# A change to a kernel

A Trainium2 kernel in raw Bass. Each change is traced through the code before it is run; then its result is given, and at the end why.

## The inputs

The reference program's inputs, by name, type and shape:

~~~text
L0_attn_x: float32 [16, 512, 128]
L0_attn_W_in: float32 [128, 512]
L0_attn_W_xp: float32 [256, 129]
L0_attn_W_B: float32 [64, 256]
L0_attn_W_C: float32 [64, 256]
L0_attn_W_out: float32 [256, 128]
L0_attn_D: float32 [256]
L0_attn_A_log: float32 []
L0_ffn_Wg: float32 [8, 128]
L0_ffn_ln_scale: float32 [8, 128]
L0_ffn_ln_bias: float32 [8, 128]
L0_ffn_W1: float32 [8, 128, 32]
L0_ffn_b1: float32 [8, 32]
L0_ffn_W2: float32 [8, 32, 128]
L0_ffn_b2: float32 [8, 128]
L1_attn_Wq: float32 [1024, 128]
L1_attn_Wk: float32 [1024, 128]
L1_attn_Wv: float32 [128, 128]
L1_attn_Wdl: float32 [192, 128]
L1_attn_Wdt: float32 [16, 128]
L1_attn_Wout: float32 [128, 128]
L1_attn_A_log: float32 [16]
L1_attn_dt_bias: float32 [16]
L1_attn_Lp: float32 [16, 12]
L1_attn_ln_g: float32 [128]
L1_attn_ln_b: float32 [128]
L1_ffn_wf: float32 [128, 128]
L1_ffn_uf: float32 [128, 128]
L1_ffn_bf: float32 [128]
L1_ffn_wi: float32 [128, 128]
L1_ffn_ui: float32 [128, 128]
L1_ffn_bi: float32 [128]
L1_ffn_wc: float32 [128, 128]
L1_ffn_uc: float32 [128, 128]
L1_ffn_bc: float32 [128]
L1_ffn_wo: float32 [128, 128]
L1_ffn_uo: float32 [128, 128]
L1_ffn_bo: float32 [128]
L1_ffn_in_c: float32 [128]
~~~

## The kernel

This version passes the check below. Parts that the changes do not touch are left out, as marked.

~~~python
import numpy as np
B, T, D = 16, 512, 128
TILES = T // 128
INNER, STATE = 256, 64
E, HID = 8, 32
H, HS, HD = 16, 64, 8
LEVELS = 10
CHUNK = 32
NODES = 32
EPS = 1e-5
BIG = 1e30
def _weight_columns():
    return {
        "Win": 2 * INNER, "wdelta": 2, "Dskip": 2, "A0": 1, "WgT": 32, "W1": E * HID,
# ... lines 15 to 21 stand in the diff
        "ident": 128, "sel6": 128, "sel7": 128, "sel_last": 128, "left": 128, "right": NODES,
        "diag": CHUNK, "own_chunk": 4, "own_head": 4, "sum_heads": CHUNK,
        "alpha_mask": 4 * 64, "beta_mask": TILES * 5 * H, "rank": E, "expert": E * HID, "b2_part": 3,
    }
def _offsets(columns):
# ... lines 27 to 31 left out
def build(nc, x, weights, consts, out):
# ... lines 33 to 37 left out
    wat, wwidth = _offsets(_weight_columns())
    cat, cwidth = _offsets(_const_columns())
    with ExitStack() as ctx:
        def sb(name, cols, dt=fp32, rows=128):
            return ctx.enter_context(nc.sbuf_tensor(name, [rows, cols], dt))
# ... lines 43 to 46 left out
        kept = wat["WinT"][0]
        W = sb("W", kept)
        K = sb("K", cwidth)
        def w(name, a=0, b=None, rows=128):
            at, width = wat[name]
            t = W if at < kept else gx
            at -= 0 if at < kept else kept
            return t[0:rows, at + a:at + (width if b is None else b)]
        def k(name, a=0, b=None, rows=128):
            at, width = cat[name]
            return K[0:rows, at + a:at + (width if b is None else b)]
        def tile(t, n, width=128):
            return t[:, n * width:(n + 1) * width]
        ident = k("ident")
        MB = sb("MB", INNER)
        MC = sb("MC", INNER)
        Mdelta = sb("Mdelta", 128)
        Gh = sb("Gh", H * 128, fp32r)
        Gl = sb("Gl", H * 128, fp32r)
        GT = sb("GT", H * 128)
        bias_u = sb("bias_u", 2)
        neg_a0 = sb("neg_a0", 1)
        neg_a1 = sb("neg_a1", H)
        expert_b = sb("expert_b", E * HID, bf16, 32)
        b2_b = sb("b2_b", D, bf16, 32)
# ... lines 72 to 112 left out
        beta = sb("beta", TILES * 5 * H)
        gx = sb("gx", H * T)
        pair = sb("pair", TILES * 512)
# ... lines 116 to 125 left out
        cgC, dts = ym[0:16, 0:T], pair[:, 0:10 * 64]
# ... lines 127 to 131 left out
        WQ, WK = w("Wq"), w("Wk")
        FIRST = 6
        end_hx = [tile(t, n, T) for t in (y, gelu, xi) for n in range(2)] + [tile(gx, n, T) for n in range(B - FIRST)]
        end_res = [tile(th, 0, T), tile(th, 1, T), xnT[:, :], xhT[:, :], xn[:, :], xh[:, :]] \
            + [tile(gx, n, T) for n in range(B - FIRST, H)] + [xin[:, :], tile(GT, 0, T), tile(GT, 1, T)] + [res[:, :]]
# ... lines 137 to 143 stand in the diff
            c0_ps c1_ps ch0_ready ch1_ready yd0_ready yd1_ready z0_ps z1_ps th0_ready th1_ready
            sz0_ready sz1_ready y0_ready y1_ready u0_ps u1_ps g0_ready g1_ready out0_ps x1_ready
            st1_ready mv1_ready ln1_ready r1_ready xn1_ready x1T_ps x1T_ready x1Th_ready x1Tl_ready vdw_ps vdw_ready hx_stored
            lam_steps lam_ready dt_in dt_act dt_steps g_ready gT_ps cgC_ready cgT_ps cgt_ready cgc_ps
            lev_diff lev_neg e4_ready alpha_steps beta_ready vp_ready r_ps r_copied m_ps m_copied
# ... lines 149 to 153 left out
        R = {n: sem(n) for n in names}
        def later(i, n=0):
            return not (isinstance(i, int) and i == 0 and n == 0)
# ... lines 157 to 166 left out
            stages(0, 1)
            with eng.Fori(1, B - 1) as i:
                stages(i, i + 1)
            stages(B - 1, None)
            after()
# ... lines 172 to 180 stand in the diff
                src = x[j:j + 1] if isinstance(j, int) else x[bass.ds(j, 1)]
                sp.dma_start(view(xin[:, :], "p (a k d) -> p a k d", a=1, d=D),
                             view(src, "a (k p) d -> p a k d", p=128)).then_inc(R["x_loaded"], 16)
            def row(dram, b):
                return view(dram[b:b + 1] if isinstance(b, int) else dram[bass.ds(b, 1)], "a p n -> p (a n)")
            def store_hx(i):
                sp.wait_ge(R["vdw_ready"], 4 * i + 4)
                sp.dma_start(view(row(hx_dram, i), "p (k d) -> p k d", d=D),
                             view(vdw[:, :], "p (k c) -> p k c", k=TILES)[:, :, 304:432]).then_inc(R["hx_stored"], 16)
            def store_res(i):
# ... lines 191 to 197 stand in the diff
                        store_res(i - 1)
                    store_hx(i)
            def after():
                def load(b):
                    half = R["end_loaded0" if b < FIRST else "end_loaded1"]
                    sp.dma_start(end_hx[b], row(hx_dram, b)).then_inc(half, 16)
                    if b < B - 1:
                        sp.dma_start(end_res[b], row(res_dram, b)).then_inc(half, 16)
                def store(b):
                    sp.wait_ge(R["end_add"], b + 1)
                    sp.dma_start(view(out[b], "(k p) d -> p k d", p=128),
                                 view(end_hx[b], "p (k d) -> p k d", d=D)).then_inc(R["end_stored"], 16)
                sp.wait_ge(R["res_stored"], 16 * (B - 1))
                sp.wait_ge(R["hx_stored"], 16 * B)
                sp.wait_ge(R["x1_ready"], B)
                sp.wait_ge(R["u1_ps"], B)
# ... lines 214 to 217 left out
                sp.wait_ge(R["s_ps"], 4 * B)
# ... lines 219 to 222 left out
                sp.wait_ge(R["end_stored"], 16 * B)
            schedule(sp, stages, before, after)
        @block.tensor
        def _(pe):
            def before():
                pe.wait_ge(R["loaded"], 48)
                for n, half in enumerate(("B", "C")):
                    rows = slice(64 * n, 64 * n + 64)
                    for q in range(2):
                        mm = pe.matmul(P0[n][:, 256 * q:256 * q + 256],
                                       w("WxpT", 128 * q, 128 * q + 128)[rows, :], w("WBC")[rows, :],
                                       start=True, stop=True)
                mm.then_inc(R["setup_ps"], 1)
                for e in range(E):
                    mm = pe.matmul(P1[0][32 * (e % 4):32 * (e % 4) + 32, e // 4:e // 4 + 1],
                                   w("W1", HID * e, HID * e + HID), w("lnb", e, e + 1), start=True, stop=True)
                mm.then_inc(R["setup_ps"], 1)
                for q in range(2):
                    mm = pe.matmul(P1[1][:, 0:128], w("WinT", 128 * q, 128 * q + 128),
                                   spread(w("wdelta", q, q + 1), [128, 128]), start=(q == 0), stop=(q == 1))
                mm.then_inc(R["setup_ps"], 1)
                pe.wait_ge(R["setup_ev"], 2)
                for n in range(2):
                    for q in range(2):
# ... lines 247 to 264 stand in the diff
                elif j == 1:
                    pe.wait_ge(R["g0_ready"], 1)
                pe.wait_ge(R["xn_ready"], j + 1)
                for n in range(TILES):
                    mm = pe.transpose(tile(P0[0], n), tile(xn, n), ident)
                mm.then_inc(R["xnT_ps"], 1)
                if not isinstance(j, int):
                    pe.wait_ge(R["ti_ready"], j - 1)
                elif j == 1:
                    pe.wait_ge(R["g1_ready"], 1)
                pe.wait_ge(R["xh_ready"], j + 1)
                for n in range(TILES):
                    mm = pe.transpose(tile(P0[1], n), tile(xh, n), ident)
                mm.then_inc(R["xhT_ps"], 1)
            def logits(j):
                if not isinstance(j, int):
                    pe.wait_ge(R["tg_ready"], j - 1)
                elif j == 1:
                    pe.wait_ge(R["x1_ready"], 1)
                pe.wait_ge(R["xnT_ready"], j + 1)
                pe.matmul(P0[2][0:32, :], w("WgT"), xnT[:, :], start=True, stop=True).then_inc(R["logit_ps"], 1)
                pe.matmul(P0[0][:, :], Mdelta[:, :], xnT[:, :], start=True, stop=True).then_inc(R["delta_ps"], 1)
            def project(j, bank, free, value, lhs, done):
                pe.wait_ge(R[free], value)
                pe.matmul(P0[bank][:, :], lhs, xnT[:, :], start=True, stop=True).then_inc(R[done], 1)
# ... lines 290 to 303 left out
            def gate_u(j, q):
# ... lines 305 to 309 left out
                pe.matmul(P0[q][:, :], expert_b[0:8, 128 * q:128 * q + 128], mask_b[0:8, :],
                          start=True, stop=False)
                pe.matmul(P0[q][:, :], w("W1", 128 * q, 128 * q + 128), xhT[:, :],
                          start=False, stop=True).then_inc(R[f"u{q}_ps"], 1)
            def out0(j):
# ... lines 315 to 317 left out
                for n in range(TILES):
                    o, t = tile(P0[2], n), slice(128 * n, 128 * n + 128)
                    pe.matmul(o, y[:, t], w("Wout0", 0, D), start=True, stop=False)
                    pe.matmul(o, y[:, 128 * n + T:128 * n + T + 128], w("Wout0", D), start=False, stop=False)
                    pe.matmul(o, gelu[:, t], w("W2", 0, D), start=False, stop=False)
                    pe.matmul(o, gelu[:, 128 * n + T:128 * n + T + 128], w("W2", D), start=False, stop=False)
                    mm = pe.matmul(o, oh_b[0:24, t], b2_b[0:24, :], start=False, stop=True)
                mm.then_inc(R["out0_ps"], 1)
# ... lines 326 to 331 stand in the diff
                mm.then_inc(R["x1T_ps"], 1)
# ... lines 333 to 338 stand in the diff
                        pe.wait_ge(R[free], 4 * j)
                    pe.matmul(P1[(2 + n) % 5][:, 0:VDW], tile(x1T, n), w("Wvdw"), start=True, stop=True)\
                        .then_inc(R["vdw_ps"], 1)
            def heads(i, a, b):
                for h in range(a, b):
                    if h < 4:
                        pe.wait_ge(R["vdw_ready"], 4 * i + h + 1)
                    else:
# ... lines 347 to 352 stand in the diff
            def gates_to_rows(i):
                if later(i):
                    pe.wait_ge(R["ob_ready"], i)
                pe.wait_ge(R["g_ready"], i + 1)
                for n in range(TILES):
                    mm = pe.transpose(P1[1][0:16, 128 * n:128 * n + 128],
                                      dts[:, 576 + 16 * n:576 + 16 * n + 16], ident)
                mm.then_inc(R["gT_ps"], 1)
            def sums_to_tokens(i):
                pe.wait_ge(R["loaded"], 48)
                pe.wait_ge(R["cgC_ready"], i + 1)
                for n in range(TILES):
                    mm = pe.transpose(P1[2][:, 16 * n:16 * n + 16], cgC[:, 128 * n:128 * n + 128], k("ident", 0, 16, 16))
                mm.then_inc(R["cgT_ps"], 1)
# ... lines 367 to 374 left out
            def left_halves(i):
                pe.wait_ge(R["vp_ready"], i + 1)
                for n in range(TILES):
# ... lines 378 to 381 left out
                    bank = P1[(3, 4, 0, 3)[n]]
                    if n == 1:
                        pe.matmul(bank[:, 384:512], tile(xn1, 0), vp[:, 512:640], start=True, stop=False)
                        pe.matmul(bank[:, 384:512], tile(xn1, 1), vp[:, 1024:1152], start=False, stop=True)
                    at = (0, 640, 1152, 1664)[n]
                    cols = 512 if n in (0, 2) else 384
                    pe.matmul(bank[:, 0:cols], tile(xn1, n), vp[:, at:at + cols], start=True, stop=True)\
# ... lines 389 to 394 stand in the diff
                    bank = P1[(4, 0, 3, 4)[g]]
                    for a in range(4):
                        h = 4 * g + a
                        mm = pe.matmul(bank[:, 120 * a:120 * a + 120], tile(GT, h),
                                       view(rs[:, 0:1920], "p (n c) -> p n c", c=128)[:, :, HD * h:HD * h + HD],
                                       start=True, stop=True)
                    mm.then_inc(R["m_ps"], 1)
            def pair_scores(i, n):
# ... lines 403 to 407 left out
                for c in range(4):
                    mm = pe.matmul(P1[1][32 * c:32 * c + 32, :], x1T[:, 128 * n + 32 * c:128 * n + 32 * c + 32],
                                   view(gx[:, :], "p (h t) -> p h t", h=H)[:, :, 128 * n + 32 * c:128 * n + 32 * c + 32],
                                   start=True, stop=True)
                mm.then_inc(R["s_ps"], 1)
# ... lines 413 to 419 left out
            def levels(i, n):
# ... lines 421 to 424 left out
                bank = P1[0]
                for c in range(2):
                    pe.matmul(bank[64 * c:64 * c + 64, 0:128], x1T[:, 128 * n + 64 * c:128 * n + 64 * c + 64],
                              node(4 * n + c), start=True, stop=True)
                full = [4 * n + 2] + [[], [3], [7], [11, 7]][n]
                for a, m in enumerate(full):
                    mm = pe.matmul(bank[:, 128 * (a + 1):128 * (a + 2)], tile(x1T, n), node(m), start=True, stop=True)
                mm.then_inc(R["lev_ps"], 1)
            def chunk_values(i, n):
# ... lines 434 to 438 left out
                for g in range(4):
                    at = 512 * n + 128 * g
                    mm = pe.matmul(tile(P1[3], g), pair[:, at:at + 128], vbd[:, at:at + 128], start=True, stop=True)
                mm.then_inc(R["y1_ps"], 1)
            def chunk_sums(i, n):
# ... lines 444 to 446 left out
                for c in range(4):
                    mm = pe.matmul(P1[4][32 * c:32 * c + 32, 0:128], k("sum_heads"),
                                   view(tile(ym, n % 2, 512), "p (g c v) -> p g c v", g=4, c=4)[:, :, c, :],
                                   start=True, stop=True)
                mm.then_inc(R["y2_ps"], 1)
            def turn_out(i):
                pe.wait_ge(R["w_ready"], 4 * i + 4)
                pe.wait_ge(R["yt_ready"], 4 * i + 4)
                for n in range(TILES):
                    mm = pe.transpose(tile(P1[1], n), tile(yt, n), ident)
                mm.then_inc(R["ytT_ps"], 1)
            def project_out(i):
                pe.wait_ge(R["ytT_ready"], i + 1)
                for n in range(TILES):
                    mm = pe.matmul(tile(P1[1], n), tile(ytT, n), w("WoutT"), start=True, stop=True)
                mm.then_inc(R["wo_ps"], 1)
            def recurrence(i, j, n):
# ... lines 464 to 468 left out
                pe.matmul(P0[n][:, :], w("gates_x", 128 * n, 128 * n + 128), x1T[:, :], start=True, stop=False)
                pe.matmul(P0[n][:, :], w("gates_c", 128 * n, 128 * n + 128), cell[:, :],
                          start=False, stop=True).then_inc(R[done], 1)
            def stages(i, j):
# ... lines 473 to 475 left out
                if i is not None:
                    heads(i, 0, 4)
                if j is not None:
                    turn_x(j)
                if i is not None:
                    heads(i, 4, 6)
                    gates_to_rows(i)
                    heads(i, 6, 7)
                    sums_to_tokens(i)
                    heads(i, 7, 8)
                if j is not None:
                    logits(j)
# ... lines 488 to 493 stand in the diff
                    cell_out()
                if i is not None:
                    heads(i, 12, 14)
                if j is not None:
# ... lines 498 to 503 stand in the diff
                    pair_scores(i, 0)
                    left_halves(i)
                    pair_levels(i, 0)
                    node_matrices(i)
# ... lines 508 to 549 left out
            def cell_out():
                pe.wait_ge(R["c_ready"], B)
                pe.wait_ge(R["tf_ready"], B)
                for n in range(TILES):
                    mm = pe.matmul(tile(P0[0], n), tile(cell, n), w("uo"), start=True, stop=True)
                mm.then_inc(R["cp_ps"], 1)
            schedule(pe, stages, before, lambda: None)
        @block.scalar
        def _(act):
            def logs():
                act.preload_act_table_set("natural_log_exp_and_others")
            def gelus():
# ... lines 562 to 567 stand in the diff
                act.wait_ge(R["setup_ps"], 1)
                for n in range(2):
                    cp = act.activation(tile(xi, n, 512), P0[n][:, :], ACT.Copy)
                cp.then_inc(R["setup_ev"], 1)
                act.wait_ge(R["setup_ps"], 3)
                act.activation(Mdelta[:, :], P1[1][:, 0:128], ACT.Copy).then_inc(R["setup_ev"], 1)
                act.wait_ge(R["setup_ps"], 4)
# ... lines 575 to 589 stand in the diff
                    .then_inc(R["ln0_steps"], 1)
                act.wait_ge(R["ln0_steps"], 2 * j + 1)
                act.activation(sm0[:, 4:8], sm0[:, 0:4], ACT.Exp, scale=-0.5).then_inc(R["r0_ready"], 1)
                act.wait_ge(R["vr_steps"], 2 * j + 2)
                act.activation(sm0[:, 16:20], sm0[:, 12:16], ACT.Ln, bias=EPS).then_inc(R["ln0_steps"], 1)
                act.wait_ge(R["ln0_steps"], 2 * j + 2)
                act.activation(sm0[:, 20:24], sm0[:, 16:20], ACT.Exp, scale=-0.5).then_inc(R["q0_ready"], 1)
            def turned(j):
# ... lines 598 to 600 left out
                act.activation(xnT[:, :], P0[0][:, :], ACT.Copy).then_inc(R["xnT_ready"], 1)
# ... lines 602 to 604 left out
                act.activation(xhT[:, :], P0[1][:, :], ACT.Copy).then_inc(R["xhT_ready"], 1)
            def delta(j):
# ... lines 607 to 609 left out
                act.activation(sp0[:, :], P0[0][:, :], ACT.Abs).then_inc(R["sp0_steps"], 1)
                act.wait_ge(R["sp0_steps"], 3 * j + 1)
                act.activation(sp0[:, :], sp0[:, :], ACT.Exp, scale=-1.0).then_inc(R["sp0_steps"], 1)
                act.wait_ge(R["sp0_steps"], 3 * j + 2)
                act.activation(sp0[:, :], sp0[:, :], ACT.Ln, bias=1.0).then_inc(R["sp0_steps"], 1)
            def decay(j):
                act.wait_ge(R["delta_ready"], j + 1)
                act.activation(decay0[:, :], decay0[:, :], ACT.Exp, scale=neg_a0[:, 0:1]).then_inc(R["decay0_ready"], 1)
            def xi_copy(j):
                if later(j):
                    act.wait_ge(R["yd1_ready"], j)
                for q, bank in ((0, 1), (1, 2)):
                    act.wait_ge(R[f"xi{q}_ps"], j + 1)
                    act.activation(tile(xi, q, T), P0[bank][:, :], ACT.Copy).then_inc(R[f"xi{q}_ready"], 1)
            def gates0(j):
                for q, bank in ((0, 1), (1, 2)):
# ... lines 626 to 628 left out
                    act.activation(tile(th, q, T), P0[bank][:, :], ACT.Tanh, scale=0.5).then_inc(R[f"th{q}_ready"], 1)
                if later(j):
                    act.wait_ge(R["out0_ps"], j)
                for q in range(2):
                    act.wait_ge(R[f"u{q}_ps"], j + 1)
                    act.activation(tile(gelu, q, T), P0[q][:, :], ACT.Gelu, bias=bias_u[:, q:q + 1])\
                        .then_inc(R[f"g{q}_ready"], 1)
            def rstd(i, mv, sm, ready, ln, done):
# ... lines 637 to 640 left out
                act.activation(sm[:, 4:8], sm[:, 0:4], ACT.Exp, scale=-0.5).then_inc(R[done], 1)
            def rstd2(i):
                rstd(i, mv2[:, :], sm2, "mv2_ready", "ln2_ready", "r2_ready")
            def turned1(i):
# ... lines 645 to 648 left out
                act.activation(x1T[:, :], P1[0][:, :], ACT.Copy).then_inc(R["x1T_ready"], 1)
                if later(i):
                    act.wait_ge(R["gx_ps"], 16 * i)
                act.activation(x1Th[:, :], P1[0][:, :], ACT.Copy).then_inc(R["x1Th_ready"], 1)
            def values(i):
# ... lines 654 to 659 left out
                for n in range(TILES):
                    act.wait_ge(R["vdw_ps"], 4 * i + n + 1)
                    act.activation(tile(vdw, n, VDW), P1[(2 + n) % 5][:, 0:VDW], ACT.Copy)\
                        .then_inc(R["vdw_ready"], 1)
            def heads(i, a, b):
                for h in range(a, b):
                    if h == 0:
                        if later(i):
                            act.wait_ge(R["s_ps"], 4 * i)
                    act.wait_ge(R["gx_ps"], 16 * i + h + 1)
                    act.activation(tile(gx, h, T), head_bank(h)[:, :], ACT.Copy).then_inc(R["gx_copied"], 1)
            def gate_logs(i):
# ... lines 672 to 674 left out
                act.activation(dts[:, 128:192], dts[:, 64:128], ACT.Exp, scale=-1.0).then_inc(R["dt_act"], 1)
                act.wait_ge(R["dt_act"], 3 * i + 2)
                act.activation(dts[:, 192:256], dts[:, 128:192], ACT.Ln, bias=1.0).then_inc(R["dt_act"], 1)
            def lam_logs(i):
# ... lines 679 to 689 left out
                act.activation(lam[:, :], lam[:, :], ACT.Exp, scale=-1.0).then_inc(R["lam_steps"], 1)
# ... lines 691 to 695 left out
            def pair_decay(i):
                act.wait_ge(R["diff_ready"], i + 1)
                act.activation(pair[:, :], pair[:, :], ACT.Abs).then_inc(R["diff_abs"], 1)
                act.wait_ge(R["diff_abs"], i + 1)
                act.activation(pair[:, :], pair[:, :], ACT.Exp, scale=-1.0).then_inc(R["decay_ready"], 1)
            def left_halves(i):
# ... lines 702 to 705 left out
                for n in range(TILES):
                    cols = 384 if n == 3 else 512
                    act.wait_ge(R["r_ps"], 4 * i + n + 1)
                    act.activation(rs[:, 512 * n:512 * n + cols], P1[(3, 4, 0, 3)[n]][:, 0:cols], ACT.Copy)\
                        .then_inc(R["r_copied"], 1)
            def node_matrices(i):
                act.wait_ge(R["nodesT_ready"], i + 1)
                for g in range(4):
                    act.wait_ge(R["m_ps"], 4 * i + g + 1)
                    src = view(P1[(4, 0, 3, 4)[g]][:, 0:480], "p (a n e) -> p a n e", a=4, e=HD)
                    dst = view(ms[:, 0:1920], "p (n g a e) -> p g a n e", g=4, a=4, e=HD)[:, g]
                    for a in range(4):
                        cp = act.activation(dst[:, a], src[:, a], ACT.Copy)
                    cp.then_inc(R["m_copied"], 1)
            def project_out(i):
                act.wait_ge(R["ytT_ps"], i + 1)
                act.activation(ytT[:, :], P1[1][:, :], ACT.Copy).then_inc(R["ytT_ready"], 1)
            def recurrence(i, n):
                ps, done = (("f_ps", "tf_ready"), ("i_ps", "ti_ready"), ("g_ps", "tg_ready"))[n]
                act.wait_ge(R[ps], i + 1)
                act.activation((tf, ti, tg)[n][:, :], P0[n][:, :], ACT.Tanh, bias=w("gate_b", n, n + 1),
                               scale=(0.5, 0.5, 1.0)[n]).then_inc(R[done], 1)
            def end_tanh(b):
# ... lines 729 to 735 stand in the diff
                    if j is None:
                        gate_logs(i)
                    heads(i, 0, 2)
                    if j is not None:
                        gate_logs(i)
                    heads(i, 2, 4)
                if j is not None:
                    turned(j)
                if i is not None:
                    heads(i, 4, 6)
# ... lines 746 to 751 left out
                if i is not None:
                    heads(i, 6, 8)
                if j is not None:
                    delta(j)
                if i is not None:
# ... lines 757 to 762 stand in the diff
                    heads(i, 12, 14)
                    if later(i):
# ... lines 765 to 770 stand in the diff
                    left_halves(i)
                    node_matrices(i)
                gelus()
                if j is not None:
                    gates0(j)
# ... lines 776 to 791 left out
                rstd2(B - 1)
                gelus()
                for b in range(FIRST, B):
                    end_tanh(b)
            schedule(act, stages, before, after)
# ... lines 797 to 802 stand in the diff
                def step(ins):
                    steps[0] += 1
                    ins.then_inc(R["folded"], 1)
                    dve.wait_ge(R["folded"], steps[0])
                part, rest = am[:, 0:128], am[:, 128:256]
                step(dve.memset(am[:, 256:384], 0.0))
                for n in range(3):
                    step(dve.tensor_copy(b2_b[:, :], b2 if n == 0 else rest))
                    step(dve.tensor_copy(part, b2_b[:, :]))
                    step(dve.tensor_tensor(rest, b2 if n == 0 else rest, part, ALU.subtract))
# ... lines 813 to 815 left out
                step(dve.tensor_copy(expert_b[:, :], k("expert", rows=32)))
                step(dve.memset(oh[:, :], 0.0))
                step(dve.memset(ones[:, :], 1.0))
                dve.wait_ge(R["setup_ps"], 2)
# ... lines 820 to 822 left out
                dl = w("Wvdw", 128, 288)
                step(dve.tensor_tensor(dl, dl, w("Lp"), ALU.mult))
                step(dve.tensor_scalar(w("Wout0"), w("Wout0"), 0.5, None, ALU.mult))
                step(dve.tensor_scalar(w("gates_c"), w("gates_c"), 0.5, None, ALU.mult))
                step(dve.tensor_scalar(w("gate_b", 0, 2), w("gate_b", 0, 2), 0.5, None, ALU.mult))
# ... lines 828 to 841 stand in the diff
                last.then_inc(R[mv_ready], 1)
            def normalise(dst, src, mv, r):
                for n in range(TILES):
                    last = dve.tensor_scalar(tile(dst, n), tile(src, n), mv[:, 2 * n:2 * n + 1], r[:, n:n + 1],
                                             ALU.subtract, ALU.mult)
                return last
            def norm0(j):
                dve.wait_ge(R["x_loaded"], 16 * (j + 1))
                stats(xin, st0, mv0, "st0_ready", "mv0_ready", j)
                dve.wait_ge(R["r0_ready"], j + 1)
                var, r = view(mv0[:, :], "p (k s) -> p k s", s=2)[:, :, 1], sm0[:, 4:8]
                dve.tensor_tensor(sm0[:, 8:12], var, r, ALU.mult).then_inc(R["vr_steps"], 1)
                if later(j):
                    dve.wait_ge(R["xnT_ps"], j)
                dve.wait_ge(R["vr_steps"], 2 * j + 1)
                dve.tensor_tensor(sm0[:, 12:16], sm0[:, 8:12], r, ALU.mult).then_inc(R["vr_steps"], 1)
                normalise(xn, xin, mv0, r).then_inc(R["xn_ready"], 1)
                dve.wait_ge(R["q0_ready"], j + 1)
                dve.tensor_tensor(sm0[:, 24:28], sm0[:, 20:24], r, ALU.mult).then_inc(R["rr_ready"], 1)
                if later(j):
                    dve.wait_ge(R["xhT_ps"], j)
                dve.wait_ge(R["rr_ready"], j + 1)
                normalise(xh, xin, mv0, sm0[:, 24:28]).then_inc(R["xh_ready"], 1)
            def turn_logits(j):
                dve.wait_ge(R["logit_ps"], j + 1)
                dve.transpose(lgT[:, :], P0[2][0:32, :]).then_inc(R["top1_steps"], 1)
            def top1(j):
# ... lines 869 to 877 left out
                dve.tensor_tensor(val, eq, spread(k("rank", rows=32).unsqueeze(1), [32, 16, E]), ALU.mult)\
# ... lines 879 to 882 left out
                rows = view(oh[:, :], "p (c r e) -> p c r e", c=16, e=E)
                for r in range(3):
                    last = dve.tensor_tensor(rows[:, :, r], val, spread(mx2.unsqueeze(2), [32, 16, E]), ALU.is_equal)
# ... lines 886 to 892 left out
                dve.tensor_scalar(mask_b[:, :], ohT[:, :], 1.0, BIG, ALU.subtract, ALU.mult)\
                    .then_inc(R["top1_steps"], 1)
            def delta(j):
# ... lines 896 to 898 left out
                dve.scalar_tensor_tensor(decay0[:, :], P0[0][:, :], 0.0, sp0[:, :], ALU.max, ALU.add)\
                    .then_inc(R["delta_ready"], 1)
            def scan_inputs(j):
                if later(j):
                    dve.wait_ge(R["out0_ps"], j)
                for q, bank in ((0, 0), (1, 1)):
                    dve.wait_ge(R[f"b{q}_ps"], j + 1)
                    dve.wait_ge(R[f"xi{q}_ready"], j + 1)
                    dve.tensor_tensor(tile(y, q, T), P0[bank][:, :], tile(xi, q, T), ALU.mult)\
                        .then_inc(R[f"bx{q}_ready"], 1)
            def scans(j):
# ... lines 910 to 914 left out
                for q, bank in ((0, 2), (1, 0)):
                    dve.wait_ge(R[f"c{q}_ps"], j + 1)
                    dve.wait_ge(R[f"h{q}_ready"], j + 1)
                    dve.tensor_tensor(tile(y, q, T), P0[bank][:, :], tile(y, q, T), ALU.mult)\
                        .then_inc(R[f"ch{q}_ready"], 1)
            def gate0(j, q):
                dve.wait_ge(R[f"th{q}_ready"], j + 1)
                dve.scalar_tensor_tensor(tile(th, q, T), tile(th, q, T), 1.0, P0[1 + q][:, :], ALU.add, ALU.mult)\
# ... lines 923 to 927 left out
            def sum0(j):
# ... lines 929 to 931 left out
                dve.tensor_tensor(x1[:, :], P0[2][:, :], xin[:, :], ALU.add).then_inc(R["x1_ready"], 1)
# ... lines 933 to 940 left out
            def gate_inputs(i):
                c = lambda n: dts[:, 64 * n:64 * n + 64]
                heads = lambda ap: view(ap, "p (k h) -> p k h", k=TILES)
# ... lines 944 to 946 left out
                dve.tensor_tensor(heads(c(0)), view(vdw[:, :], "p (k c) -> p k c", k=TILES)[:, :, 288:304],
                                  spread(w("dtb").unsqueeze(1), [128, TILES, H]), ALU.add).then_inc(R["dt_in"], 1)
            def gates1(i):
                c = lambda n: dts[:, 64 * n:64 * n + 64]
                heads = lambda ap: view(ap, "p (k h) -> p k h", k=TILES)
                dve.wait_ge(R["dt_act"], 3 * i + 2)
                dve.tensor_scalar(c(4), c(2), 1.0, 1.0, ALU.add, ALU.subtract).then_inc(R["dt_steps"], 1)
# ... lines 954 to 966 left out
                dve.tensor_tensor(heads(c(9)), heads(c(8)), spread(neg_a1[:, :].unsqueeze(1), [128, TILES, H]), ALU.mult)\
# ... lines 968 to 1002 left out
            def level_factors(i):
                dve.wait_ge(R["cgc_ps"], i + 1)
                P = P1[2]
                dve.tensor_tensor(view(lev[:, 0:128], "p (a m) -> p a m", a=2), view(P[:, 64:192], "p (a m) -> p a m", a=2),
                                  spread(cgt[:, :].unsqueeze(1), [128, 2, 64]), ALU.subtract)
                dve.tensor_tensor(view(lev[:, 128:192], "p (a b h) -> p a b h", a=2, b=2),
                                  spread(view(P[:, 192:224], "p (a h) -> p a h", a=2).unsqueeze(2), [128, 2, 2, H]),
                                  view(cgt[:, :], "p (a b h) -> p a b h", a=2, b=2), ALU.subtract)
                dve.tensor_tensor(view(lev[:, 192:256], "p (a h) -> p a h", a=TILES),
                                  spread(P[:, 224:240].unsqueeze(1), [128, TILES, H]),
                                  view(cgt[:, :], "p (a h) -> p a h", a=TILES), ALU.subtract).then_inc(R["lev_diff"], 1)
# ... lines 1014 to 1016 left out
            def level_weights(i):
# ... lines 1018 to 1029 left out
                dve.tensor_tensor(bt[:, :, 0:2], spread(e[:, :, 0:1], [128, TILES, 2, H]), bm[:, :, 0:2], ALU.mult)
                dve.tensor_tensor(bt[:, :, 2:5], e[:, :, 1:4], bm[:, :, 2:5], ALU.mult).then_inc(R["beta_ready"], 1)
            def token_rows(i):
# ... lines 1033 to 1035 left out
                dve.transpose(view(pair[:, :], "p (m t) -> p m t", t=CHUNK), spread(cgt[:, :].unsqueeze(2), [128, 64, CHUNK]))\
                    .then_inc(R["cgrow_ready"], 1)
            def pair_weights(i, n):
# ... lines 1039 to 1041 left out
                dve.tensor_tensor(tile(pair, n, 512), tile(pair, n, 512), P1[2][:, :], ALU.mult)\
# ... lines 1043 to 1046 left out
                dve.tensor_tensor(tile(pair, n, 512), tile(pair, n, 512), tile(self_lam, n, 512), ALU.add)\
# ... lines 1048 to 1050 left out
                dve.tensor_tensor(tile(pair, n, 512), tile(pair, n, 512), P1[1][:, :], ALU.mult)\
                    .then_inc(R["w_ready"], 1)
            def level_sum(i, n):
# ... lines 1054 to 1056 left out
                for at, level, count in runs:
                    o = view(lv[:, 128 * at:128 * (at + count)], "p (l h e) -> p l h e", l=count, e=HD)
                    p = view(P1[0][:, 128 * at:128 * (at + count)], "p (l h e) -> p l h e", l=count, e=HD)
                    last = dve.tensor_tensor(o, p, spread(al[:, level:level + count].unsqueeze(3), [128, count, H, HD]),
# ... lines 1061 to 1103 left out
            def cell_out():
                dve.wait_ge(R["cp_ps"], 1)
                dve.wait_ge(R["res_init"], B)
                dve.tensor_tensor(view(c_out[:, :], "p (k d) -> p k d", d=D), view(P0[0][:, :], "p (k d) -> p k d", d=D),
                                  spread(w("bo").unsqueeze(1), [128, TILES, D]), ALU.add).then_inc(R["cp_ready"], 1)
            def end_add(b):
                dve.wait_ge(R["end_tanh"], b + 1)
                if b == B - 1:
# ... lines 1112 to 1120 stand in the diff
                        attention_out(i - 1)
                    gate_inputs(i)
                    if later(i) and j is not None:
                        recurrence(i - 1)
                    gates1(i)
# ... lines 1126 to 1168 left out
                if j is not None:
                    gate0(j, 1)
                if i is not None:
                    own_heads(i, 2)
                    pair_weights(i, 3)
# ... lines 1174 to 1179 stand in the diff
                else:
                    sum0(j)
                    norm1(j)
                if i is not None:
                    own_heads(i, 3)
# ... lines 1185 to 1197 left out
        def _(pool):
            def residual(j):
# ... lines 1200 to 1202 left out
                pool.tensor_tensor(view(res[:, :], "p (k d) -> p k d", d=D), view(x1[:, :], "p (k d) -> p k d", d=D),
                                   spread(w("lnbias").unsqueeze(1), [128, TILES, D]), ALU.add).then_inc(R["res_init"], 1)
            def low_part(i):
                pool.wait_ge(R["loaded"], 48)
                pool.wait_ge(R["x1Th_ready"], i + 1)
                pool.tensor_tensor(x1Tl[:, :], x1T[:, :], x1Th[:, :], ALU.subtract).then_inc(R["x1Tl_ready"], 1)
# ... lines 1209 to 1235 left out
            def pair_differences(i):
                pool.wait_ge(R["loaded"], 48)
                pool.wait_ge(R["cgrow_ready"], i + 1)
                pw = view(pair[:, :], "p (m t) -> p m t", t=CHUNK)
                pool.tensor_tensor(pw, pw, spread(cgt[:, :].unsqueeze(2), [128, 64, CHUNK]), ALU.subtract)\
                    .then_inc(R["diff_ready"], 1)
            def level_values(i):
# ... lines 1243 to 1246 left out
                for n, runs in enumerate((((0, 5),), ((0, 3), (4, 1)), ((0, 4),), ((0, 3),))):
                    v = view(vdw[:, VDW * n:VDW * n + 128], "p (h e) -> p h e", e=HD)
                    bt = view(beta[:, 80 * n:80 * n + 80], "p (s h) -> p s h", h=H)
                    for slot, count in runs:
                        last = pool.tensor_tensor(view(vp[:, at:at + 128 * count], "p (s h e) -> p s h e", s=count, e=HD),
                                                  spread(v.unsqueeze(1), [128, count, H, HD]),
                                                  spread(bt[:, slot:slot + count].unsqueeze(3), [128, count, H, HD]),
# ... lines 1254 to 1256 left out
            def keep_skip(i):
                pool.wait_ge(R["loaded"], 48)
# ... lines 1259 to 1261 left out
            def finish(i):
                pool.wait_ge(R["n_ready"], i + 1)
                pool.tensor_tensor(view(skip[:, :], "p (k d) -> p k d", d=D), view(skip[:, :], "p (k d) -> p k d", d=D),
                                   spread(w("lng").unsqueeze(1), [128, TILES, D]), ALU.mult).then_inc(R["ng_ready"], 1)
# ... lines 1266 to 1293 left out
def _columns_of(a, rows=128):
    n = a.shape[0] // rows
    return a.reshape(n, rows, -1).transpose(1, 0, 2).reshape(rows, -1)
# ... lines 1297 to 1302 left out
def _consts():
# ... lines 1304 to 1310 left out
    for level in range(5, 0, -1):
        size = 1 << level
        for m in range(CHUNK // size):
            inside = (q // size == m)
            first = q % size < size // 2
            right[:, at] = inside & ~first
            for chunk in range(4):
                left[32 * chunk + at, :] = inside & first & (c == chunk)
            at += 1
    alpha = np.zeros((128, 4, TILES, H), np.float32)
# ... lines 1321 to 1324 left out
    beta = np.zeros((128, TILES, 5, H), np.float32)
# ... lines 1326 to 1345 left out
    return _pack(_const_columns(), parts)
def kernel(**inputs):
    import numpy as _np
    import concourse.bacc as _bacc
    from concourse import mybir as _mybir
# ... lines 1351 to 1356 stand in the diff
        "A0": rows(a["L0_attn_A_log"]), "WgT": a["L0_ffn_Wg"].T,
        "W1": a["L0_ffn_W1"].transpose(1, 0, 2).reshape(D, -1), "lns": a["L0_ffn_ln_scale"].T,
        "lnb": a["L0_ffn_ln_bias"].T, "b1": _columns_of(a["L0_ffn_b1"].reshape(-1, 1)),
        "Wout0": _columns_of(a["L0_attn_W_out"]), "W2": _columns_of(a["L0_ffn_W2"].reshape(E * HID, D)),
        "b2": _np.concatenate([a["L0_ffn_b2"]] * 3, 0),
        "WinT": _columns_of(a["L0_attn_W_in"][:, :INNER].T), "WxpT": w_xp[:, 1:].T,
        "WBC": _np.concatenate([a["L0_attn_W_B"], a["L0_attn_W_C"]], 0),
        "Wvdw": _np.concatenate([a["L1_attn_Wv"].T,
                                 a["L1_attn_Wdl"].reshape(H, 12, D)[:, :LEVELS].reshape(-1, D).T,
                                 a["L1_attn_Wdt"].T, a["L1_ffn_wo"].T], 1),
        "Lp": rows(a["L1_attn_Lp"][:, :LEVELS]), "dtb": rows(a["L1_attn_dt_bias"]), "A1": rows(a["L1_attn_A_log"]),
        "lng": rows(a["L1_attn_ln_g"]), "lnbias": rows(a["L1_attn_ln_b"]), "WoutT": a["L1_attn_Wout"].T,
        "gates_x": _np.concatenate([a["L1_ffn_wf"].T, a["L1_ffn_wi"].T, a["L1_ffn_wc"].T], 1),
# ... lines 1370 to 1376 stand in the diff
        "in_weights": _pack(_weight_columns(), parts),
        "in_consts": _consts(),
    }
    nc = _bacc.Bacc("TRN2", target_bir_lowering=False, num_devices=1)
    fp32 = _mybir.dt.float32
    args = [nc.dram_tensor(name, v.shape, fp32, kind="ExternalInput").ap() for name, v in arrays.items()]
    args.append(nc.dram_tensor("out_0", (B, T, D), fp32, kind="ExternalOutput").ap())
# ... lines 1384 to 1386 left out
~~~

## The check

Each version is built for the chip and then run in the instruction-level simulator with its race detector on. The run must end, and the outputs must be finite and agree with the reference within bounds. A version can fail by a data race, a semaphore race, a deadlock, NaN or inf, wrong values, a read of memory that it has not written, or a refusal by the build. The simulator fills memory that was never written with NaN and refuses most reads of bytes that still belong to an earlier tile. The race detector takes semaphore waits and drains, with what follows from them, as order. Queue order serves between TensorE's matmuls and transposes, except in the row-tile case below; on another engine it does not order a compute instruction's write after an earlier compute instruction's read, whatever the distance. It also counts as data races, when nothing orders them, two engines on one PSUM bank and 32-partition quadrant, reads included; two matmuls from different row tiles of one tiling mode into one bank and quadrant; and two Pool instructions in which different Q7 cores both read or both write the same 16 partitions, the cores being counted from each operand's start partition. A wait on an engine's compute instruction covers its earlier compute instructions. Most reads of SBUF or PSUM bytes last written under another tensor's name are refused, padding included.

## Change 1, to the kernel above

~~~diff
--- before.py
+++ after.py
@@ -15,7 +15,7 @@
         "lns": E, "lnb": E, "b1": 2, "Wout0": 2 * D, "W2": 2 * D, "b2": D,
         "Wvdw": 128 + 160 + 16 + 128, "dtb": H, "A1": H, "lng": D, "lnbias": D,
         "WoutT": D, "gates_x": 3 * D, "gates_c": 3 * D, "gate_b": 3, "uo": D, "bo": D, "c0": 1,
-        "WinT": 2 * D, "WxpT": INNER, "WBC": INNER, "Lp": 160, "Wq": H * D, "Wk": H * D,
+        "WinT": 2 * D, "WxpT": INNER, "WBC": INNER, "Lp": 160, "Wq": H * D // 2, "Wk": H * D // 2,
     }
 def _const_columns():
     return {
@@ -137,7 +137,7 @@
         c_out = x1
         P0 = [psum(f"p0_{n}") for n in range(3)]
         P1 = [psum(f"p1_{n}") for n in range(5)]
-        names = """loaded folded setup_ps setup_ev setup_done
+        names = """loaded heads_loaded folded setup_ps setup_ev setup_done G_ps G_ready Gh_ready Gl_ready
             x_loaded st0_ready mv0_ready ln0_steps r0_ready vr_steps q0_ready rr_ready xn_ready xh_ready
             xnT_ps xhT_ps xnT_ready xhT_ready logit_ps top1_steps ohT_ready delta_ps sp0_steps delta_ready decay0_ready
             xi0_ps xi1_ps xi0_ready xi1_ready b0_ps b1_ps bx0_ready bx1_ready h0_ready h1_ready
@@ -172,9 +172,12 @@
         @block.sync
         def _(sp):
             def before():
+                load_x(0)
+                first = wat["Wq"][0]
+                sp.dma_start(gx[:, 0:first - kept], weights[:, kept:first]).then_inc(R["loaded"], 16)
+                sp.dma_start(K[:, :], consts).then_inc(R["loaded"], 16)
                 sp.dma_start(W[:, :], weights[:, 0:kept]).then_inc(R["loaded"], 16)
-                sp.dma_start(gx[:, 0:wwidth - kept], weights[:, kept:wwidth]).then_inc(R["loaded"], 16)
-                sp.dma_start(K[:, :], consts).then_inc(R["loaded"], 16)
+                sp.dma_start(gx[:, first - kept:wwidth - kept], weights[:, first:wwidth]).then_inc(R["heads_loaded"], 16)
             def load_x(j):
                 if later(j):
                     sp.wait_ge(R["x1_ready"], j)
@@ -191,7 +194,7 @@
                 sp.wait_ge(R["res_ready"], i + 1)
                 sp.dma_start(row(res_dram, i), res[:, :]).then_inc(R["res_stored"], 16)
             def stages(i, j):
-                if j is not None:
+                if i is not None and j is not None:
                     load_x(j)
                 if i is not None:
                     if later(i):
@@ -247,18 +250,19 @@
                         mm = pe.matmul(P1[2][:, 256 * n:256 * n + 256], w("WinT", 128 * q, 128 * q + 128),
                                        tile(xi, n, 512)[:, 256 * q:256 * q + 256], start=(q == 0), stop=(q == 1))
                 mm.then_inc(R["setup_ps"], 1)
-                for g in range(4):
-                    for n, (lhs, rhs) in enumerate(((WQ, WK), (WK, WQ))):
-                        bank = (P1[3], P1[4])[n] if g % 2 == 0 else (P0[2], P0[1])[n]
-                        if g >= 2:
-                            pe.wait_ge(R["setup_ev"], 6 + 2 * (g - 2) + n + 1)
-                        for a in range(4):
-                            h = 4 * g + a
-                            rows, cols = slice(0, HS), slice(D * h, D * h + D)
-                            mm = pe.matmul(bank[:, 128 * a:128 * a + 128], lhs[rows, cols], rhs[rows, cols],
-                                           start=True, stop=True)
-                        mm.then_inc(R["setup_ps"], 1)
-                pe.wait_ge(R["setup_done"], 4)
+                pe.wait_ge(R["setup_done"], 3)
+            def fold_heads(a, b):
+                pe.wait_ge(R["heads_loaded"], 16)
+                for m in range(a, b):
+                    g, lhs, rhs = m // 2, (WQ, WK)[m % 2], (WK, WQ)[m % 2]
+                    if m >= 5:
+                        pe.wait_ge(R["G_ready"], m - 4)
+                    for a in range(4):
+                        h = 4 * g + a
+                        rows, cols = slice(HS * (h // 8), HS * (h // 8) + HS), slice(D * (h % 8), D * (h % 8) + D)
+                        mm = pe.matmul(P1[m % 5][:, 128 * a:128 * a + 128], lhs[rows, cols], rhs[rows, cols],
+                                       start=True, stop=True)
+                    mm.then_inc(R["G_ps"], 1)
             def turn_x(j):
                 if not isinstance(j, int):
                     pe.wait_ge(R["tf_ready"], j - 1)
@@ -326,6 +330,8 @@
             def turn_x1(j):
                 if later(j):
                     pe.wait_ge(R["lev_ready"], 4 * j)
+                else:
+                    pe.wait_ge(R["G_ready"], 8)
                 pe.wait_ge(R["xn1_ready"], j + 1)
                 for n in range(TILES):
                     mm = pe.transpose(tile(P1[0], n), tile(xn1, n), ident)
@@ -333,6 +339,8 @@
             def values(j):
                 pe.wait_ge(R["x1T_ready"], j + 1)
                 for n, free in enumerate(("dlam_ready", "ym_ready", "yt_ready", "x1Th_ready")):
+                    if n == 0 and not later(j):
+                        pe.wait_ge(R["G_ready"], 8)
                     if n == 3:
                         pe.wait_ge(R[free], j + 1)
                     elif later(j):
@@ -347,6 +355,8 @@
                         pe.wait_ge(R["gx_copied"], 16 * i + h - 2)
                     if h == 0:
                         pe.wait_ge(R["x1Tl_ready"], i + 1)
+                        if not later(i):
+                            pe.wait_ge(R["Gl_ready"], 1)
                     pe.matmul(head_bank(h)[:, :], tile(Gl, h), x1Th[:, :], start=True, stop=False)
                     pe.matmul(head_bank(h)[:, :], tile(Gh, h), x1Tl[:, :], start=False, stop=False)
                     pe.matmul(head_bank(h)[:, :], tile(Gh, h), x1Th[:, :], start=False, stop=True).then_inc(R["gx_ps"], 1)
@@ -389,6 +399,8 @@
                         .then_inc(R["r_ps"], 1)
             def node_matrices(i):
                 pe.wait_ge(R["r_copied"], 4 * i + 4)
+                if not later(i):
+                    pe.wait_ge(R["G_ready"], 8)
                 for g in range(4):
                     if g == 3:
                         pe.wait_ge(R["m_copied"], 4 * i + 1)
@@ -488,6 +500,8 @@
                 if i is not None:
                     left_ends(i)
                     heads(i, 8, 12)
+                else:
+                    fold_heads(0, 5)
                 if j is not None:
                     scan_x(j)
                 else:
@@ -498,6 +512,8 @@
                     scan_b(j)
                 if i is not None:
                     heads(i, 14, H)
+                else:
+                    fold_heads(5, 8)
                 if j is not None:
                     scan_c(j)
                 if i is not None:
@@ -562,6 +578,7 @@
                 act.preload_act_table_set("gelu_and_others")
             def before():
                 logs()
+                rstd0(0)
                 act.wait_ge(R["loaded"], 48)
                 act.activation(neg_a0[:, :], w("A0"), ACT.Exp).then_inc(R["setup_ev"], 1)
                 act.activation(neg_a1[:, :], w("A1"), ACT.Exp).then_inc(R["setup_done"], 1)
@@ -575,15 +592,16 @@
                 act.activation(MB[:, :], P1[2][:, 0:256], ACT.Copy).then_inc(R["setup_ev"], 1)
                 act.activation(MC[:, :], P1[2][:, 256:512], ACT.Copy).then_inc(R["setup_ev"], 1)
                 act.mul(w("uo"), w("uo"), 0.5).then_inc(R["setup_ev"], 1)
-                for g in range(4):
-                    for n, dst in enumerate((pair, GT)):
-                        bank = (P1[3], P1[4])[n] if g % 2 == 0 else (P0[2], P0[1])[n]
-                        act.wait_ge(R["setup_ps"], 5 + 2 * g + n)
-                        act.activation(tile(dst, g, 512), bank[:, :], ACT.Copy, scale=HS ** -0.5)\
-                            .then_inc(R["setup_ev"], 1)
-                act.wait_ge(R["setup_ev"], 14)
-                act.activation(Gh[:, :], pair[:, :], ACT.Copy).then_inc(R["setup_done"], 1)
+                act.wait_ge(R["setup_ev"], 6)
                 act.mul(neg_a0[:, :], neg_a0[:, :], -1.0).then_inc(R["setup_done"], 1)
+            def fold_heads(a, b):
+                for m in range(a, b):
+                    act.wait_ge(R["G_ps"], m + 1)
+                    act.activation(tile((pair, GT)[m % 2], m // 2, 512), P1[m % 5][:, :], ACT.Copy, scale=HS ** -0.5)\
+                        .then_inc(R["G_ready"], 1)
+                if b == 8:
+                    act.wait_ge(R["G_ready"], 8)
+                    act.activation(Gh[:, :], pair[:, :], ACT.Copy).then_inc(R["Gh_ready"], 1)
             def rstd0(j):
                 act.wait_ge(R["mv0_ready"], j + 1)
                 act.activation(sm0[:, 0:4], view(mv0[:, :], "p (k s) -> p k s", s=2)[:, :, 1], ACT.Ln, bias=EPS)\
@@ -729,7 +747,7 @@
                 act.wait_ge(R["end_sum"], b + 1)
                 act.activation(end_hx[b], end_hx[b], ACT.Tanh).then_inc(R["end_tanh"], 1)
             def stages(i, j):
-                if j is not None:
+                if i is not None and j is not None:
                     rstd0(j)
                 if i is not None:
                     values(i)
@@ -757,6 +775,8 @@
                     heads(i, 8, 10)
                     level_decay(i)
                     heads(i, 10, 12)
+                else:
+                    fold_heads(0, 5)
                 if j is not None:
                     xi_copy(j)
                 if i is not None:
@@ -765,6 +785,8 @@
                         rstd2(i - 1)
                 if j is not None:
                     decay(j)
+                if i is None:
+                    fold_heads(5, 8)
                 if i is not None:
                     heads(i, 14, H)
                     pair_decay(i)
@@ -797,6 +819,7 @@
         @block.vector
         def _(dve):
             def before():
+                norm0(0)
                 dve.wait_ge(R["loaded"], 48)
                 b2 = w("b2", rows=32)
                 steps = [0]
@@ -828,14 +851,17 @@
                 step(dve.tensor_scalar(cell[:, :], spread(w("c0"), [128, T]), 2.0, None, ALU.mult))
                 dve.wait_ge(R["setup_done"], 1)
                 step(dve.tensor_scalar(neg_a1[:, :], neg_a1[:, :], -1.0, None, ALU.mult))
+                dve.sem_inc(R["setup_done"], 1)
                 dve.wait_ge(R["setup_done"], 3)
-                dve.tensor_tensor(Gl[:, :], pair[:, :], Gh[:, :], ALU.subtract).then_inc(R["setup_done"], 1)
-                dve.wait_ge(R["setup_done"], 4)
+            def heads_low_part():
+                dve.wait_ge(R["Gh_ready"], 1)
+                dve.tensor_tensor(Gl[:, :], pair[:, :], Gh[:, :], ALU.subtract).then_inc(R["Gl_ready"], 1)
             def stats(src, st, mv, st_ready, mv_ready, i):
                 for n in range(TILES):
                     last = dve.bn_stats(st[:, 6 * n:6 * n + 6], tile(src, n))
                 last.then_inc(R[st_ready], 1)
-                dve.wait_ge(R["loaded"], 48)
+                if not isinstance(i, int):
+                    dve.wait_ge(R["loaded"], 48)
                 dve.wait_ge(R[st_ready], i + 1)
                 for n in range(TILES):
                     last = dve.bn_aggr(mv[:, 2 * n:2 * n + 2], st[:, 6 * n:6 * n + 6])
@@ -1112,9 +1138,9 @@
                     dve.wait_ge(R["res_ready"], B)
                 dve.tensor_tensor(end_hx[b], end_hx[b], end_res[b], ALU.add).then_inc(R["end_add"], 1)
             def stages(i, j):
-                if j is not None:
+                if i is not None and j is not None:
                     norm0(j)
-                else:
+                elif j is None:
                     recurrence(i - 1)
                 if i is not None:
                     if later(i):
@@ -1174,6 +1200,8 @@
                     level_sum(i, 2)
                     tile_sum(i, 2)
                     level_sum(i, 3)
+                if i is None:
+                    heads_low_part()
                 if j is None:
                     for b in range(FIRST):
                         end_add(b)
@@ -1351,6 +1379,7 @@
     from concourse.bass_utils import run_bass_kernel_spmd as _run
     a = {n: _np.asarray(v) for n, v in inputs.items()}
     rows = lambda v, n=128: _np.repeat(v.reshape(1, -1), n, 0)
+    heads = lambda v: _np.concatenate([_columns_of(v[:H * HS // 2], HS), _columns_of(v[H * HS // 2:], HS)], 0)
     w_xp = a["L0_attn_W_xp"]
     parts = {
         "Win": a["L0_attn_W_in"], "wdelta": _columns_of(w_xp[:, 0:1]), "Dskip": _columns_of(a["L0_attn_D"][:, None]),
@@ -1370,7 +1399,7 @@
         "gates_c": _np.concatenate([a["L1_ffn_uf"].T, a["L1_ffn_ui"].T, a["L1_ffn_uc"].T], 1),
         "gate_b": _np.stack([a["L1_ffn_bf"], a["L1_ffn_bi"], a["L1_ffn_bc"]], 1),
         "uo": a["L1_ffn_uo"].T, "bo": rows(a["L1_ffn_bo"]), "c0": a["L1_ffn_in_c"][:, None],
-        "Wq": _columns_of(a["L1_attn_Wq"], HS), "Wk": _columns_of(a["L1_attn_Wk"], HS),
+        "Wq": heads(a["L1_attn_Wq"]), "Wk": heads(a["L1_attn_Wk"]),
     }
     arrays = {
         "in_x": _np.ascontiguousarray(a["L0_attn_x"]),
~~~

### Trace

1. Hunks in order.
 - Columns: `Wq`, `Wk` shrink from `H * D` to `H * D // 2` (2048 to 1024 each).
 - Names: adds `heads_loaded G_ps G_ready Gh_ready Gl_ready`.
 - Sync `before`: `load_x(0)` goes first, then three `loaded` DMAs (gx head, K, W), then a fourth into gx counted on `heads_loaded`. Sync `stages` loads x only when i exists.
 - PE `before`: G products leave and the wait becomes `setup_done` 3. New `fold_heads` uses P1[m % 5].
 - PE `turn_x1`, `values`, `heads`, `node_matrices`: first-trip waits on `G_ready` 8 or `Gl_ready` 1. PE `stages`: `fold_heads(0, 5)`, `fold_heads(5, 8)`.
 - ACT: `rstd0(0)` in `before`, G copies moved into `fold_heads` (pair, GT, Gh), two calls in `stages`.
 - DVE: `norm0(0)` first, a `sem_inc` on `setup_done`, Gl moved to `heads_low_part`, the `loaded` wait in `stats` only for a register index.
 - Host: `heads` packs two halves of 64 partitions.

2. Layout. The weight is 1024 rows by 128. `_columns_of(v[:512], 64)` gives n = 8 and shape 64 x 1024, and two halves stack to 128 x 1024. Head h sits at partitions 64*(h//8), columns 128*(h%8). The kernel reads `slice(HS * (h // 8), ...)`, `slice(D * (h % 8), ...)`. For h = 0: rows 0-63, cols 0-127. For h = 7: cols 896-1023. For h = 8: rows 64-127, cols 0-127. For h = 15: cols 896-1023. These agree, and the width equals 1024. The gx use is 928 + 2048 = 2976 of 8192 columns.

3. Load counts. `loaded` gets three increments of 16, so 48 is still exact. The fourth DMA writes gx[928:2976], disjoint from gx[0:928]. The only readers of Wq/Wk are the fold matmuls, behind `pe.wait_ge(R["heads_loaded"], 16)`. `load_x(0)` takes no wait because `later(0)` is false. x_loaded reaches 16 once; the loads for j = 1..15 follow in `stages`, making 16 in all.

4. Does `norm0(0)` on DVE and `rstd0(0)` on ACT, placed before everything, lock up? DVE waits x_loaded 16, then makes mv0_ready 1. ACT gives r0_ready 1. DVE makes vr_steps 1 and 2. ACT waits `vr_steps` 2 and gives q0_ready 1. DVE ends with xh_ready 1. No link needs weights or PE. Both use only xin, st0, mv0, sm0, xn, xh. The DVE scratch `am` is combined with b2 on 32 rows; its definition is left out, and the printed code shows no overlap with xn or xh. ACT runs Ln and Exp after `logs()`, so the table set is right.

5. setup_done. Increments: ACT Exp of neg_a1, `dve.sem_inc`, ACT mul of neg_a0, total 3. DVE's wait for 1 precedes its own increment, and ACT's first increment is always the Exp, so only that one meets it. Waits for 3 need all three. Could the `sem_inc` run ahead of DVE work, being sequencer work? Each earlier `step` ends in `dve.wait_ge(R["folded"], steps[0])`, the last being neg_a1's negation, so the earlier DVE work has finished.

6. setup_ev. neg_a0 1, xi copy 2, Mdelta 3, MB 4, MC 5, uo 6. The old wait for the first G copy was 6 + 1 = 7, confirming six. `act.wait_ge(R["setup_ev"], 6)` precedes the neg_a0 mul. ACT's later `decay` read of neg_a0 is behind delta_ready, from DVE, which waited for setup_done 3.

7. Old contents of the P1 banks when the fold starts. P1[0] (lnb products, consumed by the DVE setup), P1[1] (read by the Mdelta copy) and P1[2] (MB, MC) are all read before setup_done reaches 3. P0[0] and P0[1] were copied to xi by ACT earlier still. `turn_x(0)` may therefore write P0.

8. Fold banks by hand. m = 0,1,2,3,4,5,6,7 use banks 0,1,2,3,4,0,1,2. Row halves: m 0-3 have heads 0-7, rows 0-63; m 4-7 have heads 8-15, rows 64-127. So bank 0 receives row tile 0 at m = 0 and row tile 64 at m = 5. The Trainium skill (PSUM page) says two TensorE writes from different row tiles of one tiling mode into one bank and quadrant collide, and queue order is not enough. Is it ordered? m = 5 waits G_ready 1, ACT's copy of m = 0, which waited G_ps 1. m = 6 waits 2, m = 7 waits 3. The chain runs through completion of the first group each time. m = 3 and m = 4 use different banks. Closed by `pe.wait_ge(R["G_ready"], m - 4)`. The inner loop reusing `a` does no harm, since `range(a, b)` is already evaluated.

9. Cross-engine progress in stage (None, 0). PE: turn_x, logits, fold 0-4, scan_x, scan_b, fold 5-7, scan_c. ACT: turned, delta, fold 0-4, xi_copy, decay, fold 5-7, gates0. ACT's first fold needs G_ps 1-5, which PE supplies after logits. decay needs delta_ready from DVE, which needs sp0 from ACT's finished `delta` and does not need the fold. PE's scan_b needs P0 banks freed by xi_copy and DVE delta, both ahead of ACT's second fold. DVE's scans need decay0_ready, also ahead of it. No cycle appears; the exact scan waits are left out.

10. `heads_low_part` stands on DVE after `gate0(j, 1)`, which needs th1_ready, later on ACT than Gh. So Gh_ready is met. ACT's Gh waits G_ready 8, and G_ready totals 8.

11. Does a later write overtake the Gl read of pair? DVE `gate_inputs(0)` writes dts, which is pair[:, 0:640], on the same queue, where order does not protect a write after a read. The old `setup_done` 4 wait is gone. DVE then runs sum0 and norm1, whose stats waits st1_ready on bn_stats, an instruction after the Gl subtraction; that wait covers earlier DVE work. The line `dve.wait_ge(R[st_ready], i + 1)` stands between the read and the first dts write. ACT's own read of pair for Gh is covered by Gh_ready.

12. First uses after the fold. turn_x1(0) writes P1[0], last filled by m = 5, behind G_ready 8. values(0) takes P1[2], P1[3], P1[4], P1[0], also behind 8. heads(0) reads Gl and Gh behind Gl_ready 1, which follows Gh_ready. node_matrices(0) reads GT behind G_ready 8. ACT's first overwrite of gx waits gx_ps 1, after all PE folds; Lp's reader on DVE finished before setup_done 3.

13. `stats` without the `loaded` wait for int indices: the data used is xin, x1 or ob, not weights, and by norm1(0) DVE has already waited for 48. For j = 15 the absent wait orders nothing new.

14. bias_u, cell, gates_c, gate_b written by DVE setup reach PE through setup_done 3 and ACT through PE's semaphores. Operands are legal: lhs and rhs share the start partition 0 or 64, outputs cover 128 columns in one bank. Five more semaphores add to a list whose printed part is about 94; the rest of the list is left out.

15. Weighing. No fault came out. The riskiest new accesses are the second row tile into banks 0-2, closed by the `G_ready` wait in step 8, and the reuse of pair after Gl, closed by the st1_ready wait in step 11. Residual doubt lies in left-out aliases (`am`) and left-out scan waits. The forecast is a pass.

Verdict before the run: it passes the check (chance of passing: 84 in 100).

### Result

The version passed the check.

## Why change 1 passed

A near version deadlocked:

~~~text
DeadlockException: Deadlock detected!
simulate(): machine quiescent with 45 timeline(s) still parked — deadlock:
  core 0 I-1339: parked on SemWait { wait: SyncWait { sync_type: semaphore, id: 194, ant_name: Some("gx_ps"), wait_mode: sem_ge_imm, wait_value: Some(1), wait_reg: None }, receive_overhead_ns: 8 }
  core 0 I-2036: parked on SemWait { wait: SyncWait { sync_type: semaphore, id: 176, ant_name: Some("dt_act"), wait_mode: sem_ge_imm, wait_value: Some(2), wait_reg: None }, receive_overhead_ns: 7 }
[cut]
~~~

From that version to this one:

~~~diff
--- before.py
+++ after.py
@@ -1201,4 +1201,6 @@
                     tile_sum(i, 2)
                     level_sum(i, 3)
+                if i is None:
+                    heads_low_part()
                 if j is None:
                     for b in range(FIRST):
~~~

It holds because each new first-trip wait has its increment. The place the near version shows to be fragile is `Gl_ready`. At h == 0 of the first trip, PE's `heads` waits `pe.wait_ge(R["Gl_ready"], 1)`, and the only increment is in `heads_low_part`, called once on DVE under `if i is None:`. That call comes after `gate0(j, 1)`, so it needs `th1_ready`. ACT gives that after both of its `fold_heads` calls, which supply `Gh_ready`. Nothing in this chain waits on PE's `heads(0)`.

The near version defines `heads_low_part` but lacks the call. `Gl_ready` stays 0 and PE issues no head product. ACT's first `heads(0, 0, 2)` then waits on `gx_ps` for `16 * i + h + 1` = 1, which is the message's I-1339. ACT issues `gate_logs(0)` behind it, so DVE's `gates1(0)` stays on `dt_act` for `3 * i + 2` = 2, which is I-2036. The printed message is cut and does not show the PE wait, but the code fixes it.

The deciding rule comes from the code: a semaphore wait needs an increment that is issued. The other main risk, two row tiles in P1[0] to P1[2], is ordered by `pe.wait_ge(R["G_ready"], m - 4)`. The Trainium skill's PSUM page requires that order.

On a chip. No chip run of this version is shown, and a pass in the simulator leaves that open.

The trace in hindsight. The forecast was right. Steps 10 and 12 decide the point that the near version breaks: step 10 places `heads_low_part` after `gate0(j, 1)` with `Gh_ready` met, and step 12 puts `heads(0)` behind `Gl_ready` 1. Step 8 closes the row-tile risk, with waits of 1, 2 and 3 for m = 5, 6 and 7. One side remark is false: step 13 says that the `loaded` wait is absent for j = 15, but `norm0` reaches j = 15 inside the `Fori`, where the index `i + 1` is a register, so `if not isinstance(i, int):` keeps the wait. This does not touch the verdict. Step 11 rests partly on the left-out body of `norm1`, step 9 on left-out scan waits, and step 4 on the left-out definition of `am`. The pass settles these three doubts for the simulator.

To carry over. When setup work moves out of a prologue into a staged loop's first trip, check for each new semaphore that the helper which increments it is actually called, and that nothing ahead of the call waits on that waiter.
